# A change to a kernel

A Trainium2 kernel in Tile for eight cores. Each change is traced through the code before it is run; then its result is given, and at the end why.

## The inputs

From the reference program:

~~~python
kernel_name = 'mk_xattn_ffn_d1_seqx_r8_776fa1'
_drawn_inputs = setup_float32
def setup_float32(seed: int=0):
    np.random.seed(seed)
    _w = jnp.asarray
    def _rec_inputs():
        import jax
        import jax.numpy as jnp
        _rk = jax.random.key(0)
        x = 7.22e-05 + 1 * jax.random.normal(jax.random.fold_in(_rk, 1), (16, 128, 256), jnp.float32)
        _lenS = 128 - jax.random.randint(jax.random.fold_in(_rk, 7), (16,), 0, max(1, 128 // 4) + 1, jnp.int32)
        _lenS2 = 128 - jax.random.randint(jax.random.fold_in(_rk, 8), (16,), 0, max(1, 128 // 4) + 1, jnp.int32)
        _ctx_512P = jax.random.normal(jax.random.fold_in(_rk, 11), (16, 16, 64), jnp.float32)
        _ctx_512c = jax.random.dirichlet(jax.random.fold_in(_rk, 511), 0.3 * jnp.ones((16,), jnp.float32), (16, 128))
        _ctx_512t = jnp.einsum('bsk,bkd->bsd', _ctx_512c, _ctx_512P)
        _ctx_512t = _ctx_512t * jax.lax.rsqrt(jnp.mean(jnp.square(_ctx_512t)) + 1e-12) * 0.953939
        ctx_512 = -0.000514642 + 1.00011 * (_ctx_512t + 0.3 * jax.random.normal(jax.random.fold_in(_rk, 611), (16, 128, 64), jnp.float32))
        return (x, ctx_512)
    x, ctx_512 = _rec_inputs()
    def _L0_xattn_setup():
        import jax, jax.numpy as jnp
        import numpy as np
        import math
        NUM_Q_HEADS = 32
        NUM_KV_HEADS = 8
        key = jax.random.key(0)
        k1, k2, k3 = jax.random.split(key, 3)
        B, S, E = (2, 256, 256)
        kv_E = NUM_KV_HEADS * (E // NUM_Q_HEADS)
        q = jax.random.normal(k1, (B, S, E), dtype=jnp.float32)
        k = jax.random.normal(k2, (B, S, kv_E), dtype=jnp.float32)
        v = jax.random.normal(k3, (B, S, kv_E), dtype=jnp.float32)
        return {'q': q, 'k': k, 'v': v}
    _L0_xattn_all = _L0_xattn_setup()
    _L0_xattn_in = {k: v for k, v in _L0_xattn_all.items() if k in ()}
    del _L0_xattn_all
    def _L0_ffn_setup():
        import jax, jax.numpy as jnp
        import numpy as np
        NUM_ACT = 2
        key = jax.random.key(0)
        k1, k2, k3, k4, k5 = jax.random.split(key, 5)
        B, S, D, I, E = (4, 64, 256, 512, 8)
        x = jax.random.normal(k1, (B, S, D), dtype=jnp.float32)
        gate_w = jax.random.normal(k2, (E, D), dtype=jnp.float32) * 0.02
        w1 = jax.random.normal(k3, (E, I, D), dtype=jnp.float32) * 0.02
        w2 = jax.random.normal(k4, (E, D, I), dtype=jnp.float32) * 0.02
        w3 = jax.random.normal(k5, (E, I, D), dtype=jnp.float32) * 0.02
        return {'x': x, 'gate_w': gate_w, 'w1': w1, 'w2': w2, 'w3': w3}
    _L0_ffn_all = _L0_ffn_setup()
    _L0_ffn_in = {k: v for k, v in _L0_ffn_all.items() if k in ('gate_w', 'w1', 'w2', 'w3')}
    del _L0_ffn_all
    return {'x': x, 'ctx_512': ctx_512, 'L0_ffn_gate_w': _L0_ffn_in['gate_w'], 'L0_ffn_w1': _L0_ffn_in['w1'], 'L0_ffn_w2': _L0_ffn_in['w2'], 'L0_ffn_w3': _L0_ffn_in['w3']}
def setup_float32(seed=0):
    import zlib
    import numpy as np
    out = dict(_drawn_inputs(seed))
    spreads = {}
    factors = {'L0_ffn_gate_w': 5.254, 'L0_ffn_w1': 4.615, 'L0_ffn_w2': 4.568, 'L0_ffn_w3': 4.567}
    for name, (base, spread) in spreads.items():
        noise = np.random.default_rng([zlib.crc32(name.encode()), seed]).standard_normal(out[name].shape)
        drawn = base * np.exp(spread * noise) if base else spread * noise
        out[name] = jnp.asarray(drawn.astype(out[name].dtype))
    for name, factor in factors.items():
        out[name] = (out[name] * factor).astype(out[name].dtype)
    return out
def setup_inputs():
    return {k: jnp.asarray(v).astype(jnp.bfloat16) for k, v in setup_float32(0).items()}
~~~

## The kernel

This version passes the check below.

~~~python
import numpy as np
import ml_dtypes
from concourse import bass, mybir
AF = mybir.ActivationFunctionType
OP = mybir.AluOpType
AX = mybir.AxisListType
F32 = mybir.dt.float32
F16 = mybir.dt.float16
I32 = mybir.dt.int32
BF = mybir.dt.bfloat16
PSUM = bass.MemoryType.PSUM
R8 = ("core_a", "core_b", "hbm")
SCALE = float(1.0 / np.sqrt(8.0))
K2MAX = 198.0
def input_shard_spec():
    return {
        "x": (R8, None, None),
        "ctx_512": (R8, None, None),
        "L0_ffn_w1": (R8, None, None),
        "L0_ffn_w2": (R8, None, None),
        "L0_ffn_w3": (R8, None, None),
    }
def slow_path(tc, S):
    nc = tc.nc
    V, A, T, G = nc.vector, nc.scalar, nc.tensor, nc.gpsimd
    xs, cs, idf, gT, wall = S["xs"], S["cs"], S["idf"], S["gT"], S["wall"]
    with tc.tile_pool(name="sl", bufs=1) as sl, tc.tile_pool(name="sps", bufs=1, space=PSUM) as sp:
        q = sl.tile([128, 2, 256], F32, name="sq")
        kf = sl.tile([128, 2, 64], F32, name="skf")
        o = sl.tile([128, 2, 256], F32, name="so")
        mv = sl.tile([128, 2, 2], F32, name="smv")
        st = sl.tile([128, 6], F32, name="sst")
        r = sl.tile([128, 2], F32, name="sr")
        x1 = sl.tile([128, 2, 256], F32, name="sx1")
        xT = sl.tile([128, 2, 2, 128], BF, name="sxT")
        xT32 = sl.tile([128, 2, 2, 128], F32, name="sxT32")
        gt = sl.tile([128, 2, 8], F32, name="sgt")
        def ln(dst, src):
            for b in range(2):
                V.bn_stats(st[:], src[:, b, :])
                V.bn_aggr(mv[:, b, :], st[:])
            V.tensor_scalar(r[:], mv[:, :, 1], 1e-5, None, OP.add)
            for b in range(2):
                G.tensor_tensor(r[:, b:b + 1], r[:, b:b + 1], S["mh"], OP.pow)
            for b in range(2):
                V.tensor_scalar(dst[:, b, :], src[:, b, :], mv[:, b, 0:1], r[:, b:b + 1], OP.subtract, OP.mult)
        ln(q, xs)
        V.tensor_copy(kf[:], cs[:])
        qt = sl.tile([8, 5, 128], F32, name="sqt")
        mx = sl.tile([128, 4], F32, name="smx")
        pe = sl.tile([128, 4, 128], F32, name="spe")
        pt = sl.tile([128, 4, 128], F32, name="spt")
        sm = sl.tile([128, 4], F32, name="ssm")
        xk = sl.tile([128, 40], F32, name="sxk")
        ov = sl.tile([128, 32], F32, name="sov")
        ps5 = sp.tile([8, 4, 128], F32, name="sps5")
        ps6 = sp.tile([8, 128], F32, name="sps6")
        pss = sp.tile([128, 4, 128], F32, name="spss")
        pso = sp.tile([128, 4, 8], F32, name="spso")
        for b in range(2):
            with tc.For_i(0, 8, 1) as kh:
                V.tensor_copy(xk[:, 0:32], q[:, b, bass.ds(kh * 32, 32)])
                V.tensor_copy(xk[:, 32:40], kf[:, b, bass.ds(kh * 8, 8)])
                for g in range(4):
                    T.transpose(ps5[:, g, :], xk[:, g * 8:g * 8 + 8], idf)
                T.transpose(ps6[:], xk[:, 32:40], idf)
                V.tensor_copy(qt[:, 0:4, :], ps5[:])
                V.tensor_copy(qt[:, 4, :], ps6[:])
                for g in range(4):
                    T.matmul(pss[:, g, :], qt[:, g, :], qt[:, 4, :], start=True, stop=True)
                V.reduce_max(mx[:], pss[:], axis=AX.X)
                V.tensor_tensor(pe[:], pss[:], mx[:].unsqueeze(2).to_broadcast([128, 4, 128]), OP.subtract)
                A.activation(pe[:], pe[:], AF.Exp, scale=SCALE)
                V.reduce_sum(sm[:], pe[:], axis=AX.X)
                V.reciprocal(sm[:], sm[:])
                for g in range(4):
                    T.transpose(pss[:, g, :], pe[:, g, :], idf)
                V.tensor_copy(pt[:], pss[:])
                for g in range(4):
                    T.matmul(pso[:, g, :], pt[:, g, :], xk[:, 32:40], start=True, stop=True)
                V.tensor_tensor(ov[:].rearrange("p (g d) -> p g d", d=8), pso[:],
                                sm[:].unsqueeze(2).to_broadcast([128, 4, 8]), OP.mult)
                V.tensor_copy(o[:, b, bass.ds(kh * 32, 32)], ov[:])
        V.tensor_tensor(x1[:], o[:], xs[:], OP.add)
        ln(q, x1)
        tp = sp.tile([128, 2, 128], F32, name="stp")
        lg = sp.tile([128, 8], F32, name="slg")
        m8 = sl.tile([128, 8], F32, name="sm8")
        ex = sl.tile([128, 8], F32, name="sex")
        dn = sl.tile([128, 1], F32, name="sdn")
        for b in range(2):
            for k in range(2):
                T.transpose(tp[:, k, :], q[:, b, k * 128:(k + 1) * 128], idf)
            V.tensor_copy(xT32[:, :, b, :], tp[:])
            V.tensor_copy(xT[:, :, b, :], tp[:])
            for k in range(2):
                T.matmul(lg[:], xT32[:, k, b, :], gT[:, k, :], start=(k == 0), stop=(k == 1))
            V.max(m8[:], lg[:])
            V.tensor_scalar(ex[:], lg[:], m8[:, 0:1], None, OP.subtract)
            A.activation(ex[:], ex[:], AF.Exp)
            V.scalar_tensor_tensor(gt[:, b, :], lg[:], m8[:, 1:2], ex[:], OP.is_ge, OP.mult)
            V.reduce_sum(dn[:], gt[:, b, :], axis=AX.X)
            V.reciprocal(dn[:], dn[:])
            V.tensor_scalar(gt[:, b, :], gt[:, b, :], dn[:], None, OP.mult)
        we = sl.tile([128, 4, 768], BF, name="swe")
        ge = sl.tile([128, 2], F32, name="sge")
        s1 = sl.tile([128, 256], BF, name="ss1")
        hT = sl.tile([128, 4, 256], BF, name="shT")
        h13 = sp.tile([128, 2, 256], F32, name="sh13")
        yp = sp.tile([128, 2, 256], F32, name="syp")
        with tc.For_i(0, 8, 1) as e:
            for c in range(4):
                V.tensor_copy(we[:, c, :], wall[c][:, bass.ds(e, 1), :].rearrange("p o f -> p (o f)"))
            V.tensor_copy(ge[:], gt[:, :, bass.ds(e, 1)].rearrange("p b o -> p (b o)"))
            for c in range(4):
                for j in range(2):
                    for k in range(2):
                        T.matmul(h13[:, j, :], we[:, c, (j * 2 + k) * 128:(j * 2 + k + 1) * 128],
                                 xT[:, k].rearrange("p b t -> p (b t)"), start=(k == 0), stop=(k == 1))
                A.activation(s1[:], h13[:, 0, :], AF.Silu)
                V.tensor_tensor(hT[:, c, :], h13[:, 1, :], s1[:], OP.mult)
            for b in range(2):
                for c in range(4):
                    T.matmul(yp[:, b, :], hT[:, c, b * 128:(b + 1) * 128], we[:, c, 512:768], start=(c == 0), stop=(c == 3))
                V.scalar_tensor_tensor(x1[:, b, :], yp[:, b, :], ge[:, b:b + 1], x1[:, b, :], OP.mult, OP.add)
        V.tensor_copy(S["x1"][:], x1[:])
        for h in range(2):
            V.memset(S["xg"][h][:], 0.0)
        for t in S["zero"]:
            V.memset(t[:], 0.0)
        V.memset(S["mk1"][:], 1.0)
        A.activation(s1[:, 0:1], mv[:, 0, 0:1], AF.Silu)
def kernel(tc, ins, outs):
    nc = tc.nc
    x, ctx, gate = ins["x"], ins["ctx_512"], ins["L0_ffn_gate_w"]
    w1, w2, w3 = ins["L0_ffn_w1"], ins["L0_ffn_w2"], ins["L0_ffn_w3"]
    out = outs[0]
    V, A, T, G = nc.vector, nc.scalar, nc.tensor, nc.gpsimd
    ET = mybir.EngineType
    eye = np.eye(128, dtype=np.float32)
    up = np.triu(np.ones((128, 128), np.float32))
    one = np.ones((128, 128), np.float32)
    iot = np.tile(np.arange(1, 129, dtype=np.float32)[None], (128, 1))
    gm = np.zeros((128, 4), np.float32)
    for p in range(128):
        gm[p, (p // 8) % 4] = 1.0
    ca_d = nc.inline_tensor(eye.astype(np.float16), name="c_a")
    cs_d = nc.inline_tensor(np.concatenate([gm, np.full((128, 1), -0.5, np.float32), np.full((128, 1), np.e, np.float32), eye[:, 0:8]], 1).copy(), name="c_s")
    cb_d = nc.inline_tensor(np.concatenate([eye, up, one, iot], 1).astype(ml_dtypes.bfloat16), name="c_b")
    cf_d = nc.inline_tensor(eye.copy(), name="c_f")
    with tc.tile_pool(name="sb", bufs=1) as sb, tc.tile_pool(name="wk", bufs=2) as wk:
        cs = sb.tile([128, 2, 64], BF, name="cs")
        nc.scalar.dma_start(out=cs[:], in_=ctx.rearrange("b p d -> p b d"))
        xs = sb.tile([128, 2, 256], BF, name="xs")
        nc.sync.dma_start(out=xs[:], in_=x.rearrange("b p d -> p b d"))
        cm4 = sb.tile([128, 14], F32, name="cm4")
        nc.scalar.dma_start(out=cm4[:], in_=cs_d[:])
        idh = sb.tile([128, 128], F16, name="idh")
        nc.sync.dma_start(out=idh[:], in_=ca_d[:])
        gw = sb.tile([8, 256], BF, name="gw")
        nc.sync.dma_start(out=gw[:], in_=gate[:, :])
        w1n = sb.tile([128, 4, 256], BF, name="w1n")
        w3n = sb.tile([128, 4, 256], BF, name="w3n")
        w2n = sb.tile([128, 2, 512], BF, name="w2n")
        cb = sb.tile([128, 512], BF, name="cb")
        cf = sb.tile([128, 128], F32, name="cf")
        nc.sync.dma_start(out=cb[:], in_=cb_d[:])
        nc.gpsimd.dma_start(out=w1n[:], in_=w1.rearrange("e (c p) d -> p (e c) d", p=128))
        nc.sync.dma_start(out=w3n[:], in_=w3.rearrange("e (c p) d -> p (e c) d", p=128))
        nc.gpsimd.dma_start(out=w2n[:], in_=w2.rearrange("e (c p) i -> p (e c) i", p=128))
        nc.sync.dma_start(out=cf[:], in_=cf_d[:])
        idb, upt, ones, iota = cb[:, 0:128], cb[:, 128:256], cb[:, 256:384], cb[:, 384:512]
        idf, mh, ebase, id8 = cf[:], cm4[:, 4:5], cm4[:, 5:6], cm4[0:8, 6:14]
        wmine = [sb.tile([128, 768], BF, name=f"wmine{c}") for c in range(4)]
        wall = [sb.tile([128, 8, 768], BF, name=f"wall{c}") for c in range(4)]
        qT = [sb.tile([128, 2, 128], F16, name=f"qT{b}") for b in range(2)]
        kpad = [sb.tile([128, 4, 2, 128], F16, name=f"kpad{b}") for b in range(2)]
        va = sb.tile([128, 2, 8, 9], BF, name="va")
        gT = sb.tile([128, 2, 8], F32, name="gT")
        x1 = sb.tile([128, 2, 256], F32, name="x1")
        xn = [sb.tile([128, 256], BF, name=f"xn{b}") for b in range(2)]
        mk = [sb.tile([128, 8], BF, name=f"mk{b}") for b in range(2)]
        gb = [sb.tile([128, 8], BF, name=f"gb{b}") for b in range(2)]
        P = [sb.tile([128, 8, 128], BF, name=f"P{b}") for b in range(2)]
        ST = [sb.tile([128, 8, 128], BF, name=f"ST{b}") for b in range(2)]
        xg = [sb.tile([128, 2, 512], BF, name=f"xg{h}") for h in range(2)]
        gsl = sb.tile([128, 8], F32, name="gsl")
        ob = [sb.tile([128, 256], BF, name=f"ob{b}") for b in range(2)]
        flag = sb.tile([1, 1], I32, name="flag")
        warm = sb.tile([128, 512], BF, name="warm")
        lgh = [sb.tile([128, 8], F32, name=f"lgh{b}") for b in range(2)]
        m8 = [sb.tile([128, 8], F32, name=f"m8{b}") for b in range(2)]
        r2 = [sb.tile([128, 1], F32, name=f"r2{b}") for b in range(2)]
        mv2 = [sb.tile([128, 2], F32, name=f"mv2{b}") for b in range(2)]
        st2 = [sb.tile([128, 2, 6], F32, name=f"st2{b}") for b in range(2)]
        kmx = sb.tile([1, 1], F32, name="kmx")
        V.memset(warm[:], 0.0)
        G.memset(va[:], 1.0)
        def gates(b):
            d = wk.tile([128, 1], F32, name="gd")
            ed = wk.tile([128, 1], F32, name="ged")
            g1 = wk.tile([128, 1], F32, name="gg1")
            g2 = wk.tile([128, 1], F32, name="gg2")
            t = wk.tile([128, 8], F32, name="gt")
            V.tensor_scalar(d[:], m8[b][:, 1:2], m8[b][:, 0:1], r2[b][:], OP.subtract, OP.mult)
            G.tensor_tensor(ed[:], ebase, d[:], OP.pow)
            V.tensor_scalar(g1[:], ed[:], 1.0, None, OP.add)
            V.reciprocal(g1[:], g1[:])
            V.tensor_tensor(g2[:], ed[:], g1[:], OP.mult)
            V.tensor_tensor(g1[:], g1[:], g2[:], OP.subtract)
            V.tensor_scalar(t[:], lgh[b][:], m8[b][:, 0:1], g1[:], OP.is_ge, OP.mult)
            V.scalar_tensor_tensor(gb[b][:], mk[b][:], g2[:], t[:], OP.mult, OP.add)
        with tc.tile_pool(name="ps_tr", bufs=2, space=PSUM) as ptr, \
             tc.tile_pool(name="ps_sc", bufs=2, space=PSUM) as psc, \
             tc.tile_pool(name="ps_av", bufs=2, space=PSUM) as pav, \
             tc.collective(replica_groups=[list(range(8))], shared_outs=[w[:] for w in wall], sems=4) as cc, \
             tc.manual_schedule(engines={ET.PE, ET.Activation, ET.DVE, ET.Pool}):
            nc.scalar.preload_act_table(AF.Exp)
            wps = psc.tile([128, 2, 512], F32, name="sc")
            for i in range(6):
                T.matmul(wps[:, 0, :], warm[:, 0:128], warm[:], start=True, stop=True)
            def w_tr(c):
                tp = ptr.tile([128, 768], BF, name="tr")
                for wi, wn in ((0, w1n), (1, w3n)):
                    for k in range(2):
                        T.transpose(tp[:, (wi * 2 + k) * 128:(wi * 2 + k + 1) * 128], wn[:, c, k * 128:(k + 1) * 128], idb)
                for k in range(2):
                    T.transpose(tp[:, 512 + k * 128:640 + k * 128], w2n[:, k, c * 128:(c + 1) * 128], idb)
                return tp
            def w_send(c, tp, eng):
                (A.copy if eng is A else V.tensor_copy)(wmine[c][:], tp[:])
                return cc.remote_dma_broadcast_einops(wall[c][:], wmine[c][:], remote_sem=cc.sems[c], repeat="R p f -> S p R f")
            csr = cs[:].rearrange("p b (k d) -> p b k d", d=8)
            kd = [wk.tile([128, 8, 4, 8], F16, name="kd") for b in range(2)]
            mv = [wk.tile([128, 2], F32, name="mv") for b in range(2)]
            rs1 = [wk.tile([128, 1], F32, name="rs1") for b in range(2)]
            kps, qps = {}, {}
            def kdup(b):
                V.tensor_copy(kd[b][:], csr[:, b].unsqueeze(2).to_broadcast([128, 8, 4, 8]))
            def ktr(b):
                kps[b] = ptr.tile([128, 2, 128], F16, name="tr")
                for hf in range(2):
                    T.transpose(kps[b][:, hf, :], kd[b][:, hf * 4:(hf + 1) * 4, :, :].rearrange("p k s d -> p (k s d)"), idh[:])
                if b == 0:
                    for g in range(2, 4):
                        A.activation(kpad[b][:, g], kps[b][:], AF.Copy, scale=cm4[:, g:g + 1])
            def kmul(b):
                for g in range(4):
                    if b or g < 2:
                        V.tensor_scalar(kpad[b][:, g], kps[b][:], cm4[:, g:g + 1], None, OP.mult)
            def qtr(b):
                qps = ptr.tile([128, 2, 128], F16, name="tr")
                V.tensor_scalar(q[b][:], xs[:, b, :], mv[b][:, 0:1], rs1[b][:], OP.subtract, OP.mult)
                for hf in range(2):
                    T.transpose(qps[:, hf, :], q[b][:, hf * 128:(hf + 1) * 128], idh[:])
                (V.tensor_copy if b else A.copy)(qT[b][:], qps[:])
            scs, pts, opss = {}, {}, {}
            def qk(i):
                b, hf, rp = i // 4, (i // 2) % 2, i % 2
                sc = scs[i] = psc.tile([128, 2, 512], F32, name="sc")
                for g in range(4):
                    for rr in range(2):
                        r = rp * 2 + rr
                        T.matmul(sc[:, rr, g * 128:(g + 1) * 128],
                                 kpad[b][32 * r:32 * r + 32, g, hf, :],
                                 qT[b][32 * r:32 * r + 32, hf, :],
                                 start=True, stop=True, tile_position=(32 * r, 0))
            def ex(i):
                pts[i] = wk.tile([128, 2, 512], BF, name="pT")
                A.activation(pts[i][:], scs[i][:], AF.Exp, scale=SCALE)
            def av(i):
                b, hf, rp = i // 4, (i // 2) % 2, i % 2
                if rp == 0:
                    opss[i // 2] = pav.tile([128, 17, 9], F32, name="ops")
                ops = opss[i // 2]
                for rr in range(2):
                    kh = rp * 2 + rr
                    for g in range(4):
                        T.matmul(ops[:, kh * 4 + g, :], pts[i][:, rr, g * 128:(g + 1) * 128], va[:, b, hf * 4 + kh, :], start=True, stop=True)
            xts = {}
            def half_a(h):
                b, hf = h // 2, h % 2
                ops = opss[h]
                rs = wk.tile([128, 16], F32, name="rs")
                V.reciprocal(rs[:], ops[:, 0:16, 8])
                o = wk.tile([128, 16, 8], F32, name="o")
                V.tensor_tensor(o[:], ops[:, 0:16, 0:8], rs[:].unsqueeze(2).to_broadcast([128, 16, 8]), OP.mult)
                xh = x1[:, b, hf * 128:(hf + 1) * 128]
                V.tensor_tensor(xh, o[:].rearrange("p h d -> p (h d)"), xs[:, b, hf * 128:(hf + 1) * 128], OP.add)
                V.bn_stats(st2[b][:, hf, :], xh)
            def half_t(h, copy):
                b, hf = h // 2, h % 2
                xps = ptr.tile([128, 128], F32, name="tr")
                T.transpose(xps[:], x1[:, b, hf * 128:(hf + 1) * 128], idf)
                xts[h] = wk.tile([128, 128], F32, name="xT")
                copy(xts[h][:], xps[:])
            def half_l(h):
                b, hf = h // 2, h % 2
                lg = opss[h][:, 16, 0:8]
                T.matmul(lg, xts[h][:], gT[:, hf, :], start=True, stop=True)
                if hf == 0:
                    V.tensor_copy(lgh[b][:], lg)
                else:
                    V.tensor_tensor(lgh[b][:], lgh[b][:], lg, OP.add)
            def ln2(b):
                ve2 = wk.tile([128, 1], F32, name="ve2")
                V.bn_aggr(mv2[b][:], st2[b][:].rearrange("p h s -> p (h s)"))
                V.tensor_scalar(ve2[:], mv2[b][:, 1:2], 1e-5, None, OP.add)
                G.tensor_tensor(r2[b][:], ve2[:], mh, OP.pow)
                G.tensor_scalar(xn[b][:], x1[:, b, :], mv2[b][:, 0:1], r2[b][:], OP.subtract, OP.mult)
            def top2(b):
                V.max(m8[b][:], lgh[b][:])
                V.tensor_scalar(mk[b][:], lgh[b][:], m8[b][:, 1:2], None, OP.is_ge)
            pos = {}
            def cums(b):
                cps = ptr.tile([128, 8], F32, name="tr")
                if b:
                    T.matmul(cps[:], ones, mk[0][:], start=True, stop=False)
                T.matmul(cps[:], upt, mk[b][:], start=(b == 0), stop=True)
                pos[b] = wk.tile([128, 8], F32, name="pos")
                V.tensor_tensor(pos[b][:], cps[:], mk[b][:], OP.mult)
            def hot(b, es):
                for e in es:
                    V.tensor_scalar(P[b][:, e, :], iota, pos[b][:, e:e + 1], None, OP.is_equal)
            def gather(hf, gx, bs):
                for k in range(2):
                    for b in bs:
                        T.matmul(gx[:, k, :], xn[b][:, k * 128:(k + 1) * 128],
                                 P[b][:, hf * 4:(hf + 1) * 4, :].rearrange("p e s -> p (e s)"), start=(b == 0), stop=(b == 1))
            st = [wk.tile([128, 6], F32, name="st") for b in range(2)]
            ve = [wk.tile([128, 1], F32, name="ve") for b in range(2)]
            q = [wk.tile([128, 256], F16, name="q") for b in range(2)]
            V.bn_stats(st[0][:], xs[:, 0, :])
            V.bn_aggr(mv[0][:], st[0][:])
            V.tensor_scalar(ve[0][:], mv[0][:, 1:2], 1e-5, None, OP.add)
            G.tensor_tensor(rs1[0][:], ve[0][:], mh, OP.pow)
            kdup(0)
            kdup(1)
            ktr(0)
            V.bn_stats(st[1][:], xs[:, 1, :])
            ktr(1)
            qtr(0)
            kmul(0)
            V.bn_aggr(mv[1][:], st[1][:])
            V.tensor_scalar(ve[1][:], mv[1][:, 1:2], 1e-5, None, OP.add)
            G.tensor_tensor(rs1[1][:], ve[1][:], mh, OP.pow)
            qk(0)
            ex(0)
            qk(1)
            ex(1)
            kmul(1)
            G.tensor_copy(va[:, :, :, 0:8], csr)
            ks = wk.tile([128, 128], F32, name="ks")
            G.tensor_tensor(ks[:], cs[:].rearrange("p b f -> p (b f)"), cs[:].rearrange("p b f -> p (b f)"), OP.mult)
            qtr(1)
            gmn = wk.tile([8, 1], F32, name="gmn")
            gwc = wk.tile([8, 256], F32, name="gwc")
            V.reduce_sum(gmn[:], gw[:], axis=AX.X)
            V.tensor_scalar(gmn[:], gmn[:], 1.0 / 256, None, OP.mult)
            V.tensor_scalar(gwc[:], gw[:], gmn[:], None, OP.subtract)
            qk(2)
            ex(2)
            av(0)
            tp0 = w_tr(0)
            qk(3)
            ex(3)
            av(1)
            inc = w_send(0, tp0, V)
            half_a(0)
            qk(4)
            ex(4)
            av(2)
            gps = ptr.tile([128, 2, 8], F32, name="tr")
            for k in range(2):
                T.transpose(gps[:, k, :], gwc[:, k * 128:(k + 1) * 128], id8)
            V.tensor_copy(gT[:], gps[:])
            half_t(0, V.tensor_copy)
            tp1 = w_tr(1)
            qk(5)
            ex(5)
            half_l(0)
            av(3)
            w_send(1, tp1, V)
            half_a(1)
            qk(6)
            ex(6)
            av(4)
            half_t(1, V.tensor_copy)
            ln2(0)
            kr = wk.tile([128, 16], F32, name="kr")
            km = wk.tile([128, 1], F32, name="km")
            V.reduce_sum(kr[:], ks[:].rearrange("p (k d) -> p k d", d=8), axis=AX.X)
            V.reduce_max(km[:], kr[:], axis=AX.X)
            qk(7)
            ex(7)
            half_l(1)
            av(5)
            kp = ptr.tile([1, 128], F32, name="tr")
            T.transpose(kp[:], km[:], idf)
            top2(0)
            half_a(2)
            V.reduce_max(kmx[:], kp[:], axis=AX.X)
            av(6)
            cums(0)
            half_t(2, V.tensor_copy)
            hot(0, range(0, 4))
            av(7)
            half_l(2)
            half_a(3)
            tp2 = w_tr(2)
            w_send(2, tp2, A)
            half_t(3, A.copy)
            nc.scalar.preload_act_table(AF.Silu)
            ln2(1)
            hot(0, range(4, 8))
            half_l(3)
            top2(1)
            tp3 = w_tr(3)
            cums(1)
            gx0 = psc.tile([128, 2, 512], F32, name="sc")
            gx1 = psc.tile([128, 2, 512], F32, name="sc")
            hot(1, range(0, 8))
            w_send(3, tp3, A)
            cnt = ptr.tile([128, 8], F32, name="tr")
            for b in range(2):
                T.matmul(cnt[:], ones, mk[b][:], start=(b == 0), stop=(b == 1))
            gather(0, gx0, range(2))
            gather(1, gx1, range(2))
            cm = wk.tile([1, 1], F32, name="cm")
            V.reduce_max(cm[:], cnt[0:1, :], axis=AX.X)
            V.tensor_scalar(cm[:], cm[:], 128.5, None, OP.is_gt)
            V.scalar_tensor_tensor(flag[:], kmx[:], K2MAX, cm[:], OP.is_gt, OP.add)
            A.copy(xg[0][:, 0, :], gx0[:, 0, :])
            V.tensor_copy(xg[0][:, 1, :], gx0[:, 1, :])
            A.copy(xg[1][:, 0, :], gx1[:, 0, :])
            V.tensor_copy(xg[1][:, 1, :], gx1[:, 1, :])
            for c in range(4):
                cc.wait_inc(cc.sems[c], inc, acquire=[wall[c][:]])
            slow = nc.values_load(flag[:], min_val=0, max_val=2)
        with tc.If(slow != 0):
            slow_path(tc, dict(xs=xs, cs=cs, idf=idf, mh=mh, gT=gT, wall=wall, x1=x1, xg=xg,
                              zero=[lgh[1], m8[1], r2[1], gb[0]], mk1=mk[1]))
        with tc.tile_pool(name="ps_h", bufs=4, space=PSUM) as ph, \
             tc.tile_pool(name="ps_y", bufs=1, space=PSUM) as py:
            ypt = [py.tile([128, 2, 256], F32, name=f"y{i}") for i in range(4)]
            gates(0)
            gates(1)
            def up_unit(c, hf):
                h1 = ph.tile([128, 4, 128], F32, name="h")
                h3 = ph.tile([128, 4, 128], F32, name="h")
                for j in range(4):
                    e = hf * 4 + j
                    for hh, o0 in ((h1, 0), (h3, 256)):
                        for k in range(2):
                            T.matmul(hh[:, j, :], wall[c][:, e, o0 + k * 128:o0 + (k + 1) * 128],
                                     xg[hf][:, k, j * 128:(j + 1) * 128], start=(k == 0), stop=(k == 1))
                s1 = wk.tile([128, 4, 128], BF, name="s1")
                A.activation(s1[:], h1[:], AF.Silu)
                hT = wk.tile([128, 4, 128], BF, name="hT")
                V.tensor_tensor(hT[:], h3[:], s1[:], OP.mult)
                return c, hf, hT
            def down_unit(c, hf, hT):
                for j in range(4):
                    e = hf * 4 + j
                    T.matmul(ypt[e // 2][:, e % 2, :], hT[:, j, :], wall[c][:, e, 512:768],
                             start=(c == 0 and e % 2 == 0), stop=(c == 3 and e % 2 == 1))
            prev = None
            for c in range(4):
                for hf in range(2):
                    cur = up_unit(c, hf)
                    if prev:
                        down_unit(*prev)
                    prev = cur
                if c == 1:
                    for b in range(2):
                        tp = ph.tile([128, 8, 128], BF, name="h")
                        for e in range(8):
                            T.transpose(tp[:, e, :], P[b][:, e, :], idb)
                        V.tensor_copy(ST[b][:], tp[:])
                    gsp = ph.tile([128, 8], F32, name="h")
                    for e in range(8):
                        for b in range(2):
                            T.matmul(gsp[:, e:e + 1], P[b][:, e, :], gb[b][:, e:e + 1], start=(b == 0), stop=(b == 1))
                    V.tensor_copy(gsl[:], gsp[:])
            down_unit(*prev)
            ysb = [sb.tile([128, 256], BF, name=f"ysb{e}") for e in range(8)]
            for e in range(8):
                if e % 2:
                    V.tensor_scalar(ysb[e][:], ypt[e // 2][:, e % 2, :], gsl[:, e:e + 1], None, OP.mult)
                else:
                    A.activation(ysb[e][:], ypt[e // 2][:, e % 2, :], AF.Copy, scale=gsl[:, e:e + 1])
            fin = [ph.tile([128, 256], F32, name="h") for b in range(2)]
            every = [sb.tile([128, 8, 256], BF, name=f"every{b}") for b in range(2)]
            for hf in range(2):
                for b in range(2):
                    for e in range(hf * 4, hf * 4 + 4):
                        T.matmul(fin[b][:], ST[b][:, e, :], ysb[e][:], start=(e == 0), stop=(e == 7))
            with tc.collective(replica_groups=[list(range(8))], shared_outs=[t[:] for t in every], sems=2) as cc:
                for b in range(2):
                    V.tensor_tensor(ob[b][:], fin[b][:], x1[:, b, :], OP.add)
                    inc = cc.remote_dma_broadcast_einops(every[b][:], ob[b][:], remote_sem=cc.sems[b], repeat="R p f -> S p R f")
                for b in range(2):
                    cc.wait_inc(cc.sems[b], inc, acquire=[every[b][:]])
            ov = out.rearrange("(r b) p d -> p r b d", b=2)
            nc.sync.dma_start(out=ov[:, :, 0, :], in_=every[0][:])
            nc.scalar.dma_start(out=ov[:, :, 1, :], in_=every[1][:])
~~~

## The check

Each version is built for the chip and then run in the instruction-level simulator with its race detector on. The run must end, and the outputs must be finite and agree with the reference within bounds. A version can fail by a data race, a semaphore race, a deadlock, NaN or inf, wrong values, a read of memory that it has not written, or a refusal by the build. The simulator fills memory that was never written with NaN and refuses most reads of bytes that still belong to an earlier tile. Tile gives a tile its slot at its first write; tiles of one tag take their slots in the order in which the code first writes them, while other ready work may be reordered; a deadlock over slots is found when the kernel is built. The race detector takes semaphore waits and drains, with what follows from them, as order. Queue order serves between TensorE's matmuls and transposes, except in the row-tile case below; on another engine it does not order a compute instruction's write after an earlier compute instruction's read, whatever the distance. It also counts as data races, when nothing orders them, two engines on one PSUM bank and 32-partition quadrant, reads included; two matmuls from different row tiles of one tiling mode into one bank and quadrant; and two Pool instructions in which different Q7 cores both read or both write the same 16 partitions, the cores being counted from each operand's start partition. A wait on an engine's compute instruction covers its earlier compute instructions. Most reads of SBUF or PSUM bytes last written under another tensor's name are refused, padding included.

## Change 1, to the kernel above

~~~diff
--- before.py
+++ after.py
@@ -217,7 +217,7 @@
              tc.manual_schedule(engines={ET.PE, ET.Activation, ET.DVE, ET.Pool}):
             nc.scalar.preload_act_table(AF.Exp)
             wps = psc.tile([128, 2, 512], F32, name="sc")
-            for i in range(6):
+            for i in range(7):
                 T.matmul(wps[:, 0, :], warm[:, 0:128], warm[:], start=True, stop=True)
             def w_tr(c):
                 tp = ptr.tile([128, 768], BF, name="tr")
@@ -249,8 +249,8 @@
                     if b or g < 2:
                         V.tensor_scalar(kpad[b][:, g], kps[b][:], cm4[:, g:g + 1], None, OP.mult)
             def qtr(b):
-                qps = ptr.tile([128, 2, 128], F16, name="tr")
-                V.tensor_scalar(q[b][:], xs[:, b, :], mv[b][:, 0:1], rs1[b][:], OP.subtract, OP.mult)
+                qps = pav.tile([128, 2, 128], F16, name="ops")
+                (G if b else V).tensor_scalar(q[b][:], xs[:, b, :], mv[b][:, 0:1], rs1[b][:], OP.subtract, OP.mult)
                 for hf in range(2):
                     T.transpose(qps[:, hf, :], q[b][:, hf * 128:(hf + 1) * 128], idh[:])
                 (V.tensor_copy if b else A.copy)(qT[b][:], qps[:])
@@ -258,6 +258,7 @@
             def qk(i):
                 b, hf, rp = i // 4, (i // 2) % 2, i % 2
                 sc = scs[i] = psc.tile([128, 2, 512], F32, name="sc")
+                T.matmul(sc[:, 0, :], warm[:, 0:128], warm[:], start=True, stop=True)
                 for g in range(4):
                     for rr in range(2):
                         r = rp * 2 + rr
@@ -268,11 +269,13 @@
             def ex(i):
                 pts[i] = wk.tile([128, 2, 512], BF, name="pT")
                 A.activation(pts[i][:], scs[i][:], AF.Exp, scale=SCALE)
+            def o9(h):
+                return opss[h][:, 0:144].rearrange("p (h d) -> p h d", d=9)
             def av(i):
                 b, hf, rp = i // 4, (i // 2) % 2, i % 2
                 if rp == 0:
-                    opss[i // 2] = pav.tile([128, 17, 9], F32, name="ops")
-                ops = opss[i // 2]
+                    opss[i // 2] = pav.tile([128, 512], F32, name="ops")
+                ops = o9(i // 2)
                 for rr in range(2):
                     kh = rp * 2 + rr
                     for g in range(4):
@@ -280,7 +283,7 @@
             xts = {}
             def half_a(h):
                 b, hf = h // 2, h % 2
-                ops = opss[h]
+                ops = o9(h)
                 rs = wk.tile([128, 16], F32, name="rs")
                 V.reciprocal(rs[:], ops[:, 0:16, 8])
                 o = wk.tile([128, 16, 8], F32, name="o")
@@ -290,14 +293,15 @@
                 V.bn_stats(st2[b][:, hf, :], xh)
             def half_t(h, copy):
                 b, hf = h // 2, h % 2
-                xps = ptr.tile([128, 128], F32, name="tr")
-                T.transpose(xps[:], x1[:, b, hf * 128:(hf + 1) * 128], idf)
+                xps = opss[h][:, 160:288]
+                T.transpose(xps, x1[:, b, hf * 128:(hf + 1) * 128], idf)
                 xts[h] = wk.tile([128, 128], F32, name="xT")
-                copy(xts[h][:], xps[:])
+                copy(xts[h][:], xps)
             def half_l(h):
+                T.matmul(opss[h][:, 144:152], xts[h][:], gT[:, h % 2, :], start=True, stop=True)
+            def half_s(h):
                 b, hf = h // 2, h % 2
-                lg = opss[h][:, 16, 0:8]
-                T.matmul(lg, xts[h][:], gT[:, hf, :], start=True, stop=True)
+                lg = opss[h][:, 144:152]
                 if hf == 0:
                     V.tensor_copy(lgh[b][:], lg)
                 else:
@@ -313,15 +317,16 @@
                 V.tensor_scalar(mk[b][:], lgh[b][:], m8[b][:, 1:2], None, OP.is_ge)
             pos = {}
             def cums(b):
-                cps = ptr.tile([128, 8], F32, name="tr")
+                cps = ptr.tile([128, 8], F32, name="tr")[:]
                 if b:
-                    T.matmul(cps[:], ones, mk[0][:], start=True, stop=False)
-                T.matmul(cps[:], upt, mk[b][:], start=(b == 0), stop=True)
-                pos[b] = wk.tile([128, 8], F32, name="pos")
-                V.tensor_tensor(pos[b][:], cps[:], mk[b][:], OP.mult)
-            def hot(b, es):
-                for e in es:
-                    V.tensor_scalar(P[b][:, e, :], iota, pos[b][:, e:e + 1], None, OP.is_equal)
+                    T.matmul(cps, ones, mk[0][:], start=True, stop=False)
+                T.matmul(cps, upt, mk[b][:], start=(b == 0), stop=True)
+                pos[b] = wk.tile([128, 8], BF, name="pos")
+                V.tensor_tensor(pos[b][:], cps, mk[b][:], OP.mult)
+            def hot(b, e0, e1):
+                n = e1 - e0
+                V.tensor_tensor(P[b][:, e0:e1, :], iota.unsqueeze(1).to_broadcast([128, n, 128]),
+                                pos[b][:, e0:e1].unsqueeze(2).to_broadcast([128, n, 128]), OP.is_equal)
             def gather(hf, gx, bs):
                 for k in range(2):
                     for b in bs:
@@ -344,20 +349,19 @@
             V.bn_aggr(mv[1][:], st[1][:])
             V.tensor_scalar(ve[1][:], mv[1][:, 1:2], 1e-5, None, OP.add)
             G.tensor_tensor(rs1[1][:], ve[1][:], mh, OP.pow)
+            gmn = wk.tile([8, 1], F32, name="gmn")
+            gwc = wk.tile([8, 256], F32, name="gwc")
+            A.activation(gwc[:], gw[:], AF.Copy, scale=1.0 / 256, accum_out=gmn[:])
             qk(0)
             ex(0)
             qk(1)
             ex(1)
             kmul(1)
             G.tensor_copy(va[:, :, :, 0:8], csr)
+            qtr(1)
             ks = wk.tile([128, 128], F32, name="ks")
             G.tensor_tensor(ks[:], cs[:].rearrange("p b f -> p (b f)"), cs[:].rearrange("p b f -> p (b f)"), OP.mult)
-            qtr(1)
-            gmn = wk.tile([8, 1], F32, name="gmn")
-            gwc = wk.tile([8, 256], F32, name="gwc")
-            V.reduce_sum(gmn[:], gw[:], axis=AX.X)
-            V.tensor_scalar(gmn[:], gmn[:], 1.0 / 256, None, OP.mult)
-            V.tensor_scalar(gwc[:], gw[:], gmn[:], None, OP.subtract)
+            G.tensor_scalar(gwc[:], gw[:], gmn[:], None, OP.subtract)
             qk(2)
             ex(2)
             av(0)
@@ -373,15 +377,16 @@
             gps = ptr.tile([128, 2, 8], F32, name="tr")
             for k in range(2):
                 T.transpose(gps[:, k, :], gwc[:, k * 128:(k + 1) * 128], id8)
+            half_t(0, V.tensor_copy)
             V.tensor_copy(gT[:], gps[:])
-            half_t(0, V.tensor_copy)
             tp1 = w_tr(1)
             qk(5)
             ex(5)
+            av(3)
             half_l(0)
-            av(3)
+            half_a(1)
             w_send(1, tp1, V)
-            half_a(1)
+            half_s(0)
             qk(6)
             ex(6)
             av(4)
@@ -397,29 +402,32 @@
             av(5)
             kp = ptr.tile([1, 128], F32, name="tr")
             T.transpose(kp[:], km[:], idf)
+            half_s(1)
             top2(0)
             half_a(2)
             V.reduce_max(kmx[:], kp[:], axis=AX.X)
             av(6)
             cums(0)
             half_t(2, V.tensor_copy)
-            hot(0, range(0, 4))
+            tp2 = w_tr(2)
             av(7)
             half_l(2)
             half_a(3)
-            tp2 = w_tr(2)
+            half_s(2)
             w_send(2, tp2, A)
             half_t(3, A.copy)
             nc.scalar.preload_act_table(AF.Silu)
             ln2(1)
-            hot(0, range(4, 8))
+            hot(0, 0, 8)
             half_l(3)
+            half_s(3)
             top2(1)
             tp3 = w_tr(3)
             cums(1)
             gx0 = psc.tile([128, 2, 512], F32, name="sc")
             gx1 = psc.tile([128, 2, 512], F32, name="sc")
-            hot(1, range(0, 8))
+            hot(1, 0, 4)
+            hot(1, 4, 8)
             w_send(3, tp3, A)
             cnt = ptr.tile([128, 8], F32, name="tr")
             for b in range(2):
~~~

### Trace

1. Hunks in order.
- Warm-up loop: 6 to 7 matmuls into `wps` (pool `psc`).
- `qtr`: `qps` moves from tag "tr" to tag "ops" in `pav`; for b=1 the normalisation runs on Pool.
- `qk`: a full-array matmul of `warm` into `sc[:, 0, :]` ahead of the row-tiled ones.
- `o9`, `av`, `half_a`: `opss` becomes `[128, 512]` F32, heads viewed through columns 0:144.
- `half_t`: the transpose goes to `opss[h]` columns 160:288. `half_l` writes 144:152, and the new `half_s` reads it.
- `cums`, `hot`: `pos` is BF; one broadcast `tensor_tensor` replaces per-expert `tensor_scalar`.
- `gmn`/`gwc`: ACT accumulates the mean, Pool subtracts it.
- Order: `half_t(0)` before the `gT` copy, `av(3)` before `half_l(0)`, `half_a(1)` before `w_send(1)`, `w_tr(2)` earlier, `hot(0)` whole and later.

2. PSUM space. "tr" holds at most 768 BF = 1536 B, so 2 banks. "sc" is 4096 B a tile, 2 × 2 banks. "ops" is 512 F32 = 2048 B, 2 banks. The sum is 8 of 8. `qps` in "ops" is 512 B and fits its slot.

3. Does the shared "ops" tag block? First writes run qps0, qps1, opss0 (`av(0)`), opss1 (`av(2)`), opss2 (`av(4)`), opss3 (`av(6)`) over two slots.
- opss0 needs qps0 read: `A.copy` in `qtr(0)`, long before.
- opss1 needs `V.tensor_copy(qT[1])`, before `av(0)`.
- opss2 needs the last reader of opss0, `half_s(0)`. On DVE it follows `half_a(1)` and `w_send(1)`, which need `av(3)` and `tp1`; `half_s(0)` itself needs `half_l(0)`. All of these precede `av(4)` on PE.
- opss3 needs `half_s(1)`, printed before `top2(0)`, which needs `half_l(1)` and whatever DVE has ahead of it, `kr`, `km` and `w_send(1)` among it. None of these needs `av(6)`.

No cycle on this tag.

4. Tag "tr", two slots: kps0, kps1, tp0, gps, tp1, kp, cps0, tp2, tp3, cps1, cnt.
- tp0 waits for the readers of kps0 (`kmul(0)` and the two ACT copies), gps for `kmul(1)`.
- tp1 waits for `w_send(0)`, printed before `half_a(0)`.
- kp waits for the `gT` copy, and cps0 for `w_send(1)`.
- tp2, now ahead of `av(7)`, waits for `V.reduce_max(kmx[:], kp[:]...)`. DVE has only `half_s(1)`, `top2(0)`, `half_a(2)` before it; `half_a(2)` needs `av(5)`, already issued on PE.
- tp3 waits for `pos[0]`, cps1 for `w_send(2, tp2, A)`, cnt for `w_send(3)` or `pos[1]`. The ACT copy of tp2 precedes `half_t(3, A.copy)`, so it does not sit behind PE work that waits on it.

Each release stands ahead of its need.

5. Is the dummy matmul in `qk` a row-tile conflict? `T.matmul(sc[:, 0, :], warm[:, 0:128], warm[:], ...)` uses all 128 rows. Then bank rr=0 takes row tile r = rp*2: 0 for i=0, 64 for i=1, 0 for i=6; bank rr=1 takes r = rp*2+1. The conflict in the check and in the Trainium skill (PSUM) is between different row tiles of one tiling mode. A 128-row matmul is another mode and shares array rows with every 32-row tile, so the pair has queue order. Within bank 0 the remaining four matmuls all use one row tile.

6. Does that dummy damage scores? `warm` is zero from `V.memset`, an SBUF write that Tile tracks. Four g blocks of 128 columns then overwrite all 512 columns of bank 0 with `start=True`; bank 1 is not touched by the dummy. Bit clearing by `start` erases bits, not data, and no group here accumulates. For i=2 the dummy is the first write of its slot, waiting for `ex(0)`; for i=7, for `ex(5)`. Neither comes later on ACT than something PE owes. The seventh warm-up matmul only repeats a write.

7. One bank now carries three kinds of data in `opss[h]`. Columns: heads 0:144 (16 × 9), logits 144:152, transpose 160:288; disjoint. Could PE write while DVE reads? `half_t(0)` transposes `x1`, which came from `o`, read out of 0:144 by DVE: data order. `half_l` reads `xts[h]`, which is the copy out of 160:288, so that read is over. `half_s` reads what `half_l` wrote, and no later PE write hits that tile. For h=3 the copy is ACT; PE's `half_l(3)` waits on it, and DVE's `half_s(3)` on PE. No two engines overlap on one bank. Every column read is written first, and every matmul is a single-shot `start=True, stop=True`, so lost bits cost nothing.

8. Logit order. `half_s(0)` copies into `lgh[0]`, `half_s(1)` adds, then `top2(0)`; likewise `half_s(2)`, `half_s(3)`, `top2(1)`. The `gT` copy now follows `half_t(0)` but still precedes `half_l(0)`; tracing sees writer before reader. `h % 2` equals the old `hf`.

9. `(G if b else V).tensor_scalar(q[b][:], xs..., mv, rs1 ...)`: all SBUF, start partition 0, F32 scalars for a BF input and F16 output; Pool does touch no PSUM here. `rs1[1]` is written by the preceding Pool pow from partition 0, so each core reads its own 16 partitions, and Tile orders the dependence anyway. Pool order is now va, q[1], ks, gwc; none waits on a later PE step.

10. `A.activation(gwc[:], gw[:], AF.Copy, scale=1.0 / 256, accum_out=gmn[:])`: the skill (ScalarE tables) says the accumulator output sums fp32 results along the free dimension, so `gmn` is sum/256, the old mean. The scratch `gwc` is then overwritten by `G.tensor_scalar(gwc[:], gw[:], gmn[:], ...)`; the write-after-write and the read of `gmn` cross engines and are tracked. Copy sits in every table set, so Exp stays loaded. PE's `gps` transposes read the final `gwc`.

11. `pos` as BF: counts reach at most 256 (128 tokens + `ones` over batch 0), all exact in bf16; `iota` is 1..128 in bf16. Zero where the mask is zero matches no slot. Shapes: `iota.unsqueeze(1)` to [128, n, 128], `pos[:, e0:e1].unsqueeze(2)` likewise, output `P[b][:, e0:e1, :]`. Both inputs start at partition 0, one quadrant. With n=8, then 4 and 4, all experts of both batches are written before `gather`. Could the op be refused? A comparison in a two-tensor op with step-0 inputs is the least attested new form; the slow path prints the broadcast form in `tensor_tensor` and `is_ge` in `scalar_tensor_tensor`.

12. Weighing. Slots, banks, order and values all close. The riskiest new access is the dummy write to `sc[:, 0, :]` ahead of row tiles, closed by the tiling-mode wording and by the full overwrite from `sc[:, rr, g * 128:(g + 1) * 128]`. Small remaining doubts are a build refusal of the `is_equal` form or of Copy with `accum_out`. The forecast is that the version passes.

Verdict before the run: it passes the check (chance of passing: 88 in 100).

### Result

The version passed the check.

## Why change 1 passed

A near version deadlocked:

~~~text
concourse.bass_interp.DeadlockException: Deadlock detected!
Tile ops_452 (needed by I-453, InstMatmult from kernel.py::282) is waiting for a slot of tag 'ops' (without tag= or offset=, a tile's tag is its name) of pool 'ps_av' (bufs=2); all of that tag's slots are held by ops_333, ops_398.
If the tiles on a line above must be live at the same time, raise bufs= for their tag or give some of them another tag.
Core 0, ins I-454, InstMatmult from kernel.py::282 deadlocked waiting for instruction I-453, InstMatmult from kernel.py::282 to start in instruction I-454
[cut]
~~~

From that version to this one:

~~~diff
--- before.py
+++ after.py
@@ -318,5 +318,5 @@
             pos = {}
             def cums(b):
-                cps = opss[2 * b + 1][:, 288:296]
+                cps = ptr.tile([128, 8], F32, name="tr")[:]
                 if b:
                     T.matmul(cps, ones, mk[0][:], start=True, stop=False)
~~~

The easiest place to break is the two-slot tag "ops", shared by two `qps` tiles and four `opss` tiles. The message states the rule: a tile waits while all slots of its tag are held. A slot frees only after its tile's last access.

`opss[3]` is first written in `av(6)`, when `opss[1]` and `opss[2]` are the live tiles. `opss[2]` cannot free first, because `half_t(2)` and `half_l(2)` come after `av(6)`. So `opss[1]` must be finished before `av(6)`.

Here its last access is the read in `half_s(1)`, printed before `top2(0)`. That read needs `half_l(1)`, already issued on TensorE. `cps = ptr.tile([128, 8], F32, name="tr")[:]` keeps `cums(0)` off that bank.

The near version had `cps = opss[2 * b + 1][:, 288:296]`, which is `opss[1]` for b=0. `cums(0)` follows `av(6)` in the TensorE order held by `tc.manual_schedule`, so `av(6)` waited for a slot that only later TensorE work could free. Likely ops_452 is `opss[3]`, with ops_333 and ops_398 being `opss[1]` and `opss[2]`; the message gives no indices. I-454 waiting for I-453 to start fits that fixed order. The starting kernel also put `cps` in "tr".

On a chip. No chip run of this version is shown, and a pass in the simulator leaves that open.

The trace in hindsight. The forecast was right. Step 3 decided it: `opss[3]` needs `half_s(1)`, and nothing before that read needs `av(6)`. Step 4 completes it by listing cps0 under "tr".

Step 5 is false in "r = rp*2: 0 for i=0, 64 for i=1": r is 2 for i=1, and 64 is 32 * r.

Step 4 is false in "DVE has only `half_s(1)`, `top2(0)`, `half_a(2)` before it": `kr`, `km` and earlier work also precede it. Those three are what stands between `km` and the read of `kp`. The conclusion holds.

Step 12 ranked the dummy write to `sc` as riskiest, while the near run broke on "ops".

The pass settles both build doubts, the broadcast `is_equal` and Copy with `accum_out`, for this build only.

To carry over. When a change parks extra data in a tile of a rotating tag, find that tile's last access and check that it stands before the first write of the tile that must take its slot, on any engine whose order is fixed.
